# A change to a kernel

A Trainium2 kernel in raw Bass. Each change is traced through the code before it is run; then its result is given, and at the end why.

## The inputs

From the reference program:

~~~python
kernel_name = 'mk_gps_d1_gnn_r8_c8af1e'
~~~

The reference program's inputs, by name, type and shape:

~~~text
x: float32 [8192, 512]
src: int32 [131072]
dst: int32 [131072]
edge_weight: float32 [131072]
L0_gnn_weight: float32 [512, 512]
L0_mix_Wqkv: float32 [512, 1536]
L0_mix_bqkv: float32 [1536]
L0_mix_Pmat: float32 [64, 256]
L0_mix_Wproj: float32 [512, 512]
L0_mix_bproj: float32 [512]
L0_mix_W1: float32 [512, 1024]
L0_mix_b1: float32 [1024]
L0_mix_W2: float32 [1024, 512]
L0_mix_b2: float32 [512]
L0_mix_g1: float32 [512]
L0_mix_be1: float32 [512]
L0_mix_g2: float32 [512]
L0_mix_be2: float32 [512]
L0_ffn_W1: float32 [512, 512]
L0_ffn_b1: float32 [512]
L0_ffn_W2: float32 [512, 512]
L0_ffn_b2: float32 [512]
~~~

## The kernel

This version passes the check below. Parts that the changes do not touch are left out, as marked.

~~~python
import concourse.bass as bass
from concourse import mybir
from contextlib import ExitStack
F32 = mybir.dt.float32
F16 = mybir.dt.float16
I32 = mybir.dt.int32
ALU = mybir.AluOpType
ACT = mybir.ActivationFunctionType
X = mybir.AxisListType.X
P = 128
N, D, E = 8192, 512, 131072
KB = D // P
HEADS, DH, NF = 8, 64, 256
PAIRS = HEADS // 2
HID = 1024
JB = HID // P
EPS = 1e-5
KSUM_EPS = 1e-6
NT = 4
CT = NT * P
CHUNKS = N // CT
VW = DH + 1
WS = 256.0
FS = 2.0 ** 15
PARTS = ((0, 0), (0, 1), (1, 0))
MS = NT * PAIRS
BLOCKS = N // P
COLS = E // P
HALF = COLS // 2
SORT_COLS = 8
CCOLS = COLS // CHUNKS
SORT_STEPS = CCOLS // SORT_COLS
SUP = 2
SUP_EDGES = SUP * P
B1 = 1
GT = 2
GS = 5
AR = 4
SEG = -(-(E // SUP_EDGES + BLOCKS) // (CHUNKS - B1))
SEG += -SEG % AR
SUPERS = E // SUP_EDGES + BLOCKS
SEG_LAST = SUPERS - SEG * (CHUNKS - B1 - 1)
TILES = SUPERS * SUP
GROUPS = SEG * SUP // GT
GSUP = GT // SUP
MMB = 4
OHB = 4
PBD_CLEARED, EARLY_CONSTS, ALL_CONSTS = 1, 15, 26
assert GROUPS % GS == 0 and SEG % AR == 0 and SEG_LAST % AR == 0 and GT % SUP == 0
RANK_Q, RANK_K, RANK_V, RANK_E = 0, 1, (2, 3, 4), (5, 6, 7)
def order_of(uses):
    return {u: k for k, u in enumerate(uses)}
def some(name, n=4):
    return [(name, k) for k in range(n)]
def a_orders(last):
    z, x = ([], []) if last else (some("z"), some("x"))
    mm = some("q") + some("k") + some("v")
    hi = some("q") + some("k") + some("v") + z
    lo = list(hi)
    for h in range(PAIRS):
        mm += [("e", 4 * h + t) for t in range(NT)] + [("g", h)]
        hi += [("e", m - 1) for m in range(4 * h, 4 * h + NT) if m] + [("g", h)]
        for m in range(4 * h, 4 * h + NT):
            lo += ([("e", m - 2)] if m >= 2 else []) + ([("g", h - 1)] if h and m == 4 * h else [])
    lo += [("g", PAIRS - 1), ("e", MS - 2), ("e", MS - 1)] + x
    hi += [("e", MS - 1)] + x
    return order_of(mm), order_of(hi), order_of(lo), order_of(some("q") + some("k") + z + some("e", MS))
A_BODY, A_LAST = a_orders(False), a_orders(True)
MM_A = A_BODY[0]
HL_A0 = 2 * KB
HL_A = len(A_BODY[1])
HL_B0 = HL_A0 + (CHUNKS - 1) * HL_A + len(A_LAST[1])
TR_A = 2 * KB
B_STEPS = MS + 5
DOWN_AT = (1, 2, 3, B_STEPS - 1)
def b_orders(first):
    mm, tr = [], []
    for n in range(B_STEPS):
        if n < MS:
            mm.append(("e", n))
        if not first and n in DOWN_AT:
            mm.append(("down", DOWN_AT.index(n)))
        if 1 <= n <= MS:
            tr.append(("q", n - 1))
        if n >= 6 and (n - 6) % 4 == 0 and (n - 6) // 4 < NT:
            tr.append(("att", (n - 6) // 4))
        if n >= 7 and (n - 7) % 4 == 0 and (n - 7) // 4 < NT:
            mm.append(("proj", (n - 7) // 4))
    return order_of(mm + some("up", JB)), order_of(tr + some("h"))
MM_B1, TR_B = b_orders(True)
MM_B, _ = b_orders(False)
HL_BT = order_of(some("att") + some("h") + some("up", JB))
HL_B = len(HL_BT)
MM_C = order_of(some("f1") + some("f2"))
HL_CT = order_of(some("z") + some("f"))
MM_B0 = CHUNKS * len(MM_A)
MM_BB = MM_B0 + len(MM_B1) - len(MM_B)
MM_D0 = MM_BB + CHUNKS * len(MM_B)
MM_C0 = MM_D0 + NT
HL_C0 = HL_B0 + CHUNKS * HL_B
TR_B0 = CHUNKS * TR_A
TR_C0 = TR_B0 + CHUNKS * len(TR_B)
for o in (MM_A, MM_B, MM_B1, MM_C, A_BODY[3], A_LAST[3]):
    assert not len(o) % MMB
def seg_plan(count):
    plan = [2, 3, 3, 3, 2] + [1, 2, 1, 1] * 2 + [1] * 7 + [2] + [1] * KB + [0, 1] * (JB // 2)
    if count < SEG:
        plan = [0] * 6 + [1] * (B_STEPS - 7) + [2] + [0] * KB + [0] * JB
        if count == 0:
            plan = [0] * len(plan)
    plan[6] += count - sum(plan)
    assert sum(plan) == count and min(plan) >= 0
    return plan
def build(nc, x, src, dst, ew, wgT, wqkv, bqkv, pmat, wproj, bproj, w1, b1, w2, b2, g1, be1, g2, be2,
          f1T, fb1, f2T, fb2, bqkv_c, out):
    xn_d = nc.dram_tensor("xn_d", (N, D), F32).ap()
    h_d = nc.dram_tensor("h_d", (N, 2 * D), F16).ap()
    y_d = nc.dram_tensor("y_d", (N, D), F32).ap()
    agg_d = nc.dram_tensor("agg_d", (BLOCKS * P, D), F32).ap()
    qT_d = nc.dram_tensor("qT_d", (P, CHUNKS * 2 * KB * CT), F16).ap()
    slots_d = nc.dram_tensor("slots_d", (P * TILES, 3), F32).ap()
    first_d = nc.dram_tensor("first_d", (2, COLS * BLOCKS), F16).ap()
    rows = lambda a: a.rearrange("(c t p) d -> p c t d", p=P, t=NT)
    x_v, xn_v, y_v, out_v, agg_v, h_v = rows(x), rows(xn_d), rows(y_d), rows(out), rows(agg_d), rows(h_d)
    qT_v = qT_d.rearrange("p (c k) -> p c k", c=CHUNKS)
    with ExitStack() as ctx:
        def sb(name, shape, dt=F32):
            return ctx.enter_context(nc.sbuf_tensor(name, shape, dt))
        def sem(name):
            return ctx.enter_context(nc.semaphore(name))
        def layer(area, size):
            at = [0]
            def lay(*shape, dt=F32):
                n = 1
                for s in shape:
                    n *= s
                words = n if dt != F16 else n // 2
                a = area[:, at[0]:at[0] + words]
                at[0] += words
                assert at[0] <= size, at[0]
                if dt != F32:
                    a = a.bitcast(dt)
                names = "abcde"[:len(shape)]
                if len(shape) > 1:
                    a = a.rearrange(f"p ({' '.join(names)}) -> p {' '.join(names)}", **dict(zip(names, shape)))
                return a
            return at, lay
        ident = sb("ident", [P, P])
        lane_ids = sb("lane_ids", [P, P])
# ... lines 150 to 152 left out
        block_of = sb("block_of", [1, SUPERS + 1], I32)
        pbd = sb("pbd", [P, 2, 2 * NF], F16)
        kv = sb("kv", [P, HEADS, 2, VW])
        bq = sb("bq", [P, 4]); bk = sb("bk", [P, 4]); b1c = sb("b1c", [P, JB]); fb1c = sb("fb1c", [P, KB])
# ... lines 157 to 180 left out
        at, lay = layer(slots[:, :, :].rearrange("p t f -> p (t f)"), 3 * (TILES + 4))
# ... lines 182 to 185 left out
        at[0] = 0
        runs = lay(2, HALF); firstT = lay(HALF, dt=I32); hi_i = lay(HALF, dt=I32)
        ARENA = 29952
        arena = sb("arena", [P, ARENA])
        at, lay = layer(arena, ARENA)
        wqkv_s = lay(2, KB, 3 * D, dt=F16); wg_s = lay(2, KB, D, dt=F16)
        WEIGHTS_END = at[0]
# ... lines 193 to 195 left out
        kp = lay(2, 2, NT, 2 * NF, dt=F16)
# ... lines 197 to 200 left out
        at[0] = WEIGHTS_END
# ... lines 202 to 212 left out
        at[0] = 0
        qTb = lay(2, 4, CT, dt=F16); xnb = lay(NT, D)
# ... lines 215 to 221 left out
        at[0] = 0
# ... lines 223 to 229 left out
        ps = ctx.enter_context(nc.psum_tensor("ps", [P, 8, 512], F32))
# ... lines 231 to 241 left out
        S = {n: sem(n) for n in names}
# ... lines 243 to 252 left out
        SEG_CREDIT = GS * GSUP
        ACC_CREDIT = 2
        SAVED_CREDIT = AR
        OUT_CREDIT = NT
        LOADS_W = 4 + 8
        def hold(eng, s, value):
            eng.wait_ge(s, value)
            eng.sem_inc(idle, 1)
        def a_val(table, i, key, last=False):
            return i * HL_A + (HL_A0 + (A_LAST if last else A_BODY)[table][key] + 1)
        def zx_low(i, key, table=2):
            if isinstance(i, int) and i == 0:
                return order_of(some("z") + some("x"))[key] + 1
            return i * HL_A + (HL_A0 - HL_A + A_BODY[table][key] + 1)
        def b_val(i, key):
            return i * HL_B + (HL_B0 + HL_BT[key] + 1)
        def c_val(i, key):
            return i * len(HL_CT) + (HL_C0 + HL_CT[key] + 1)
        def mm_a(i, key):
            return i * len(MM_A) + (MM_A[key] + 1)
        def mm_b(i, key):
            first = isinstance(i, int) and i == 0
            return MM_B0 + MM_B1[key] + 1 if first else i * len(MM_B) + (MM_BB + MM_B[key] + 1)
        def mm_down(i, t):
            if isinstance(i, int) and i == CHUNKS - 1:
                return MM_D0 + t + 1
            return (i + 1) * len(MM_B) + (MM_BB + MM_B["down", t] + 1)
        def mm_f1(i, j):
            if isinstance(i, int) and i == 0:
                return MM_C0 + j + 1
            return i * len(MM_C) + (MM_C0 - NT + j + 1)
        def mm_f2(i, t):
            last = isinstance(i, int) and i == CHUNKS - 1
            return i * len(MM_C) + (MM_C0 + (KB if last else 2 * KB) + t + 1)
        def bank_b(i, key):
            first = isinstance(i, int) and i == 0
            return mm_bank((MM_B1 if first else MM_B)[key])
        class Chain:
            def __init__(self):
                self.base, self.n, self.i, self.per, self.first = 0, 0, None, 0, 0
            def enter(self, i, per, first=0):
                self.base += self.n
                self.i, self.per, self.first, self.n = i, per, first, 0
            def leave(self, times):
                assert self.n == self.per, (self.n, self.per)
                self.base += times * self.per
                self.i, self.n = None, 0
            def step(self, ins):
                ins.then_inc(dve_done, 1)
                self.n += 1
                return ins
            def value(self):
                if self.i is None:
                    return self.base + self.n
                return (self.i - self.first) * self.per + (self.base + self.n)
        block = ctx.enter_context(nc.Block())
        @block.sync
        def _(sp):
            cols = lambda a: a.rearrange("(p c) -> p c", p=P)
            wide = lambda w: w.rearrange("(k p) n -> p k n", p=P)
            def raw_at(start, k, n):
                return raw[:, start:start + k * n].rearrange("p (k n) -> p k n", n=n)
            sp.sem_inc(acc_saved, SAVED_CREDIT)
            sp.dma_start(srci, cols(src)).then_inc(loaded_edges, 16)
            sp.dma_start(raw_at(0, KB, 3 * D), wide(wqkv)).then_inc(loaded_w, 16)
            sp.wait_ge(slots_cleared, 1)
            sp.dma_start(slots_d.rearrange("(p t) f -> p t f", p=P), slots[:, 0:TILES, :]).then_inc(zeroed, 16)
            sp.dma_start(ewf, cols(ew)).then_inc(recs_loaded, 16)
            sp.dma_start(dsti, cols(dst)).then_inc(recs_loaded, 16)
            sp.dma_start(raw_at(KB * 3 * D, KB, D), wide(wgT)).then_inc(loaded_w, 16)
            p0 = KB * 4 * D
            sp.wait_ge(consts_made, PBD_CLEARED)
            sp.dma_start(raw[0:DH, p0:p0 + NF], pmat).then_inc(loaded_w, 16)
            sp.dma_start(raw[DH:P, p0 + NF:p0 + 2 * NF], pmat).then_inc(loaded_w, 16)
            for to, of in ((bq, bqkv_c[:, 0:4]), (bk, bqkv_c[:, 4:8]), (g1c, g1), (be1c, be1), (g2c, g2), (be2c, be2),
                           (b1c, b1), (fb1c, fb1)):
# ... lines 329 to 346 left out
            def load_first(i):
                for g in range(4):
                    w = 2 * SORT_COLS * BLOCKS
                    sp.dma_start(first[32 * g:32 * g + 2, :], first_d[:, bass.ds(i * (CCOLS * BLOCKS) + g * w, w)])\
                        .then_inc(first_loaded, 16)
# ... lines 352 to 377 left out
            sp.wait_ge(phase_done, 4)
            sp.dma_start(qTb.rearrange("p h k n -> p (h k n)"), qT_v[:, 0, :]).then_inc(qb_loaded, 16)
            sp.dma_start(xnb, xn_v[:, 0, :, :]).then_inc(xnb_loaded, 16)
            def load_q(i):
                sp.wait_ge(exp_made, (i + 1) * MS + CHUNKS * MS)
                sp.dma_start(qTb.rearrange("p h k n -> p (h k n)"), qT_v[:, (i + 1) % CHUNKS, :]).then_inc(qb_loaded, 16)
            def load_xn(i):
                sp.wait_ge(x1_made, i * NT + NT)
                sp.dma_start(xnb, xn_v[:, (i + 1) % CHUNKS, :, :]).then_inc(xnb_loaded, 16)
            def store_y(i):
                sp.wait_ge(y_made, i * NT + (NT - 1))
                sp.dma_start(y_v[:, i, 0:NT - 1, :], x1[:, 0:NT - 1, :]).then_inc(y_stored, 16)
            def store_y3(i):
                sp.wait_ge(y_made, i * NT + NT)
                sp.dma_start(y_v[:, i, NT - 1, :], y3).then_inc(y3_stored, 16)
# ... lines 393 to 411 left out
            def b_chunk(i, count):
                f1, f2, f3 = (sum(seg_plan(count)[0:n]) // AR * AR for n in (NT, MS, B_STEPS))
                flush(i, 0, f1)
                store_y(i - 1)
                flush(i, f1, f2)
                load_q(i)
                flush(i, f2, f3)
                load_xn(i)
                store_y3(i - 1)
                flush(i, f3, count)
# ... lines 422 to 424 left out
            def yx_load(i, b):
                sp.dma_start(xb[:, b, :, :], x_v[:, i, :, :]).then_inc(yx_loaded[b], 16)
                sp.dma_start(yb[:, b, :, :], y_v[:, i, :, :]).then_inc(yx_loaded[b], 16)
# ... lines 428 to 442 left out
            def agg_load(i, b):
                sp.dma_start(aggb[:, b, :, :], agg_v[:, i, :, :]).then_inc(agg_loaded[b], 16)
            def c_load(i, b):
                yx_load(i, b)
                agg_load(i, b)
            def c_store(i, b):
                sp.wait_ge(out_made, i * NT + (OUT_CREDIT + NT))
                sp.dma_start(out_v[:, i, :, :], outb[:, b, :, :]).then_inc(out_stored, 16)
                sp.wait_ge(out_stored, i * 16 + 16)
                sp.sem_inc(out_free, 1)
# ... lines 453 to 472 left out
            def const(ins):
                ins.then_inc(consts_made, 1)
                made[0] += 1
# ... lines 476 to 493 left out
            def diag(m, base):
                const(g.affine_select(out=m, in_=m, compare_op=ALU.not_equal, fill=1.0, base=base,
                                      pattern=[[-1, P]], channel_multiplier=1))
# ... lines 497 to 569 left out
            def add_x(i, b, r):
                hold(pool, yx_loaded[b], r * 32 + 32)
                g.tensor_tensor(yb[:, b, :, :], yb[:, b, :, :], xb[:, b, :, :], ALU.add).then_inc(yx_made, 1)
# ... lines 573 to 577 left out
            def add_bias(i, b):
                hold(pool, x2_made, i * NT + NT)
                if not (isinstance(i, int) and i < 2):
                    hold(pool, out_free, i - 1)
                g.tensor_tensor(outb[:, b, :, :], yb[:, b, :, :], brow[:, 0, :].unsqueeze(1).broadcast_to([P, NT, D]), ALU.add)\
                    .then_inc(x2b_made, 1)
# ... lines 584 to 595 left out
        def _(act):
            a = nc.scalar
            def weights(to, of, s, scale=WS):
                a.activation(to, of, ACT.Copy, scale=scale).then_inc(s, 1)
# ... lines 600 to 615 left out
            act.wait_ge(setup_left, 2)
            def both(t_slot, high, of, func, **kw):
                a.activation(t_slot, of, func, **kw).then_inc(tmp_made, 1)
                a.activation(high, of, func, **kw).then_inc(hi_made, 1)
            def z_high(i, k):
                act.wait_ge(tr_full, i * TR_A + (k + 1))
                both(tmp[:, k, :], hT[:, 0, k, :], ps[:, TR0 + k % 2, :], ACT.Identity, bias=be1c[:, k:k + 1],
                     scale=g1c[:, k:k + 1])
            def x_high(i, k):
                act.wait_ge(tr_full, i * TR_A + (KB + k + 1))
                a.activation(xT[:, 0, k, :], ps[:, TR0 + k % 2, :], ACT.Copy).then_inc(hi_made, 1)
            def make_z(i):
                hold(act, z_ready, i + 1)
                for t in range(NT):
                    a.activation(xz[:, t, :], xn[:, t, :], ACT.Identity, bias=shift[:, t:t + 1],
                                 scale=rstd[:, t:t + 1]).then_inc(z_made, 1)
# ... lines 632 to 636 left out
            def a_chunk(i, last=False):
                mm, hi, lo, tm = A_LAST if last else A_BODY
                tmps = list(tm)
                def slot(key):
                    u = tm[key]
                    if u >= MMB:
                        hold(act, lo_made, a_val(2, i, tmps[u - MMB], last))
                    elif isinstance(i, int) and i == 0:
                        act.wait_ge(lo_made, u + 1)
                    else:
                        hold(act, lo_made, a_val(2, i - 1, ("e", MS - MMB + u)))
                    return tmp[:, u % MMB, :]
# ... lines 649 to 651 left out
                for part, to, bias in (("q", qT, bq), ("k", kT, bk)):
                    for j in range(4):
                        s = slot((part, j))
                        act.wait_ge(mm_full, mm_a(i, (part, j)))
                        both(s, to[:, 0, j, :], mm_bank(MM_A[part, j]), ACT.Identity, bias=bias[:, j:j + 1],
                             scale=1.0 / WS)
                if not last:
                    make_z(i + 1)
                for t in range(NT):
                    act.wait_ge(mm_full, mm_a(i, ("v", t)))
                    a.activation(v[:, 0, t, :, 0:DH], mm_bank(MM_A["v", t]).rearrange("p (h e) -> p h e", e=DH),
                                 ACT.Copy, scale=1.0 / WS).then_inc(hi_made, 1)
# ... lines 664 to 669 left out
                def e_high(m):
                    act.wait_ge(exp_made, i * MS + (m + 1))
                    a.activation(kp[:, m // NT % 2, 0, m % NT, :], tmp[:, tm["e", m] % MMB, :], ACT.Copy, scale=FS)\
                        .then_inc(hi_made, 1)
                for h in range(PAIRS):
# ... lines 675 to 685 left out
                    if h == 0 and later:
                        hold(act, h_stored, i * 16)
                    act.wait_ge(mm_full, mm_a(i, ("g", h)))
                    a.activation(hb[:, h, 0, :], mm_bank(MM_A["g", h]), ACT.Copy, scale=1.0 / WS).then_inc(hi_made, 1)
                e_high(MS - 1)
# ... lines 691 to 699 left out
            def b_chunk(i):
                first = isinstance(i, int) and i == 0
                for n in range(B_STEPS):
# ... lines 703 to 709 left out
                    if 1 <= n <= MS:
                        m = n - 1
                        if m >= 2:
                            hold(act, att_full, i * MS + (m - 1))
                        act.wait_ge(tr_full, i * len(TR_B) + (TR_B0 + TR_B["q", m] + 1))
                        a.activation(qpT[:, m % 2, :, :], ps[:, TR0, :], ACT.Copy).then_inc(qpT_made, 1)
                    if ("att", (n - 6) // 4) in TR_B and (n - 6) % 4 == 0:
                        t = (n - 6) // 4
                        if t >= 2:
                            hold(act, mm_full, mm_b(i, ("proj", t - 2)))
                        act.wait_ge(tr_full, i * len(TR_B) + (TR_B0 + TR_B["att", t] + 1))
                        a.activation(attT[:, t % 2, 0, :, :], ps[:, TR0, :], ACT.Copy).then_inc(hi_made, 1)
                def slot(u):
                    if u >= MMB:
                        key = ("h", u - MMB) if u < 2 * MMB else ("up", u - 2 * MMB)
                        hold(act, lo_made, b_val(i, key))
                    elif not first:
                        hold(act, lo_made, b_val(i - 1, ("up", JB - MMB + u)))
                    return tmp_b[:, u % MMB, :]
                for k in range(KB):
                    s = slot(k)
                    act.wait_ge(tr_full, i * len(TR_B) + (TR_B0 + TR_B["h", k] + 1))
                    both(s, h2T[:, 0, k, :], ps[:, TR0 + k % 2, :], ACT.Identity, bias=be2c[:, k:k + 1], scale=g2c[:, k:k + 1])
                for j in range(JB):
                    s = slot(KB + j)
                    act.wait_ge(mm_full, mm_b(i, ("up", j)))
                    both(s, gT[:, 0, j, :], bank_b(i, ("up", j)), ACT.Gelu, bias=b1c[:, j:j + 1], scale=1.0 / WS)
            b_chunk(0)
            with act.Fori(1, CHUNKS) as i:
                b_chunk(i)
            act.wait_ge(tril_made, 2 * KB)
            act.wait_ge(mm_full, MM_D0)
            weights(flat(f1_s[:, 0]), flat(f1_raw), ffn_high)
            weights(flat(f2_s[:, 0]), flat(f2_raw), ffn_high)
            act.sem_inc(phase_done, 1)
            act.wait_ge(phase_done, 9)
            def c_chunk(i, b):
                first = isinstance(i, int) and i == 0
                for k in range(KB):
                    act.wait_ge(tr_full, i * KB + (TR_C0 + k + 1))
                    a.activation(z3T[:, 0, k, :], ps[:, Z3_BANKS[k], :], ACT.Copy).then_inc(hi_made, 1)
                for j in range(KB):
                    if not first:
                        hold(act, lo_made, c_val(i - 1, ("f", j)))
                    act.wait_ge(mm_full, mm_f1(i, j))
                    both(tmp_c[:, j, :], fT[:, b, 0, j, :], mm_bank(j), ACT.Gelu, bias=fb1c[:, j:j + 1],
                         scale=1.0 / WS)
# ... lines 757 to 762 left out
        def _(dve):
            vec = nc.vector
            ch = Chain()
            def link(ins):
                ch.step(ins)
                hold(dve, dve_done, ch.value())
            def settle():
                hold(dve, dve_done, ch.value())
            norm_at = {}
            ROOT = 3 + 3 * 3
# ... lines 773 to 793 left out
            def one_block(k, b):
                return vec.tensor_scalar(ohb[:, b, :], bucket, blkid_f[:, bass.ds(k, 1)], None, ALU.is_equal)\
                    .then_inc(onehot_made, 1)
# ... lines 797 to 803 left out
            def low(to, of, high, s, scale=WS):
                vec.scalar_tensor_tensor(to, of, scale, high, ALU.mult, ALU.subtract).then_inc(s, 1)
# ... lines 806 to 875 left out
            def statistics(of):
                for t in range(NT):
                    last = vec.bn_stats(stats[:, t, :], of[:, t, :])
                link(last)
                for t in range(NT):
                    last = vec.bn_aggr(mv[:, t, :], stats[:, t, :])
                link(last)
            def apply(to, of):
                hold(dve, dve_done, norm_at["root"])
                for t in range(NT):
                    last = vec.tensor_scalar(to[:, t, :], of[:, t, :], mv[:, t, 0:1], rstd[:, t:t + 1],
                                             ALU.subtract, ALU.mult)
                return last
            def normalise(to, of):
                statistics(of)
                for p in range(ROOT):
                    root_part(p)
                return apply(to, of)
            def norm_x(i):
                hold(dve, x_loaded, (i + 1) * 16)
                if not (isinstance(i, int) and i == 0):
                    hold(dve, xn_stored, i * 16)
                    hold(dve, tr_full, i * TR_A)
                    hold(dve, z_made, i * NT)
                normalise(xn, xz).then_inc(xn_made, 1)
                hold(dve, xn_made, i + 1)
            def norm_z(i):
                statistics(xn)
                for p in range(ROOT):
                    root_part(p)
                hold(dve, dve_done, norm_at["root"])
                vec.scalar_tensor_tensor(shift[:, :], mv[:, :, 0], -1.0, rstd[:, :], ALU.mult, ALU.mult)\
                    .then_inc(z_ready, 1)
            def rank_onehot(i, r):
                vec.tensor_tensor(
                    onehot[:, r % 2, :, :],
                    bucket[:, bass.ds(i * CCOLS + r * SORT_COLS, SORT_COLS)].unsqueeze(2)
                    .broadcast_to([P, SORT_COLS, BLOCKS]),
                    block_ids[:, :].unsqueeze(1).broadcast_to([P, SORT_COLS, BLOCKS]), ALU.is_equal)\
                    .then_inc(onehot_made, 1)
            def rank(i, r):
                hold(dve, rank_full, i * SORT_STEPS + (r + 1))
                settle()
                vec.tensor_tensor(picked, ps[:, RANK_BANK, :].rearrange("p (c b) -> p c b", b=BLOCKS),
                                  onehot[:, r % 2, :, :], ALU.mult).then_inc(rank_free, 1)
                hold(dve, rank_free, i * SORT_STEPS + (r + 2))
                ch.step(vec.tensor_reduce(pos[:, r * SORT_COLS:(r + 1) * SORT_COLS], picked, X, ALU.add))
                if r + 2 < SORT_STEPS:
                    rank_onehot(i, r + 2)
            def z_low(i, k, slot, value):
                hold(dve, hi_made, value)
                vec.tensor_tensor(hT[:, 1, k, :], tmp[:, slot, :], hT[:, 0, k, :], ALU.subtract).then_inc(lo_made, 1)
            def x_low(i, k, value):
                hold(dve, hi_made, value)
                vec.tensor_tensor(xT[:, 1, k, :], ps[:, TR0 + k % 2, :], xT[:, 0, k, :], ALU.subtract)\
                    .then_inc(lo_made, 1)
# ... lines 932 to 938 left out
            def kv_add(i, h):
                hold(dve, kv_full, i * PAIRS + (h + 1))
                to = kv[:, 2 * h:2 * h + 2, :, :].rearrange("p h c e -> p (h c e)")
                vec.scalar_tensor_tensor(to, ps[:, KV_BANK, 0:4 * VW], 1.0 / (FS * float(NF) ** 0.5), to,
                                         ALU.mult, ALU.add).then_inc(kv_free, 1)
            def a_chunk(i, last=False):
# ... lines 945 to 951 left out
                def qk_low(part, to, j):
                    hold(dve, hi_made, high((part, j)))
                    vec.tensor_tensor(to[:, 1, j, :], tmp[:, tm[part, j] % MMB, :], to[:, 0, j, :], ALU.subtract)\
                        .then_inc(lo_made, 1)
# ... lines 956 to 965 left out
                for t in range(NT):
                    hold(dve, hi_made, high(("v", t)))
                    vec.scalar_tensor_tensor(v[:, 1, t, :, 0:DH],
                                             mm_bank(MM_A["v", t]).rearrange("p (h e) -> p h e", e=DH), 1.0 / WS,
                                             v[:, 0, t, :, 0:DH], ALU.mult, ALU.subtract).then_inc(lo_made, 1)
                    if t < len(RANK_V):
                        rank(i, RANK_V[t])
# ... lines 973 to 975 left out
                def e_low(m):
                    hold(dve, hi_made, high(("e", m)))
                    vec.scalar_tensor_tensor(kp[:, m // NT % 2, 1, m % NT, :], tmp[:, tm["e", m] % MMB, :], FS,
                                             kp[:, m // NT % 2, 0, m % NT, :], ALU.mult, ALU.subtract)\
                        .then_inc(lo_made, 1)
                def g_low(h):
                    hold(dve, hi_made, high(("g", h)))
                    vec.scalar_tensor_tensor(hb[:, h, 1, :], mm_bank(MM_A["g", h]), 1.0 / WS, hb[:, h, 0, :],
                                             ALU.mult, ALU.subtract).then_inc(lo_made, 1)
# ... lines 985 to 1017 left out
            A_LINKS = 2 * (2 + ROOT) + SORT_STEPS + 2
# ... lines 1019 to 1031 left out
            def make_oh(s, b):
                for t in range(SUP):
                    c = s * SUP + t
                    w = slots16[:, bass.ds(c, 1), 2:4].rearrange("p a h -> p (a h)")
                    last = vec.scalar_tensor_tensor(
                        oh[:, b * SUP + t, :, :], lane_ids[:, :].unsqueeze(1).broadcast_to([P, 2, P]),
                        slots[:, bass.ds(c, 1), 0], w.unsqueeze(2).broadcast_to([P, 2, P]), ALU.is_equal, ALU.mult)
                last.then_inc(oh_made, 1)
            def seg_sum(i, k):
                s = (i - B1) * SEG + k
                hold(dve, seg_full, s + (SEG_CREDIT + 1))
                hold(dve, acc_saved, s + 1)
                hold(dve, acc_made, s + ACC_CREDIT)
                vec.scalar_tensor_tensor(acc[:, k % AR, :], acc[:, (k - 1) % AR, :], keep[:, bass.ds(s, 1)],
                                         ps[:, SEG0 + k % 2, :], ALU.mult, ALU.add).then_inc(acc_made, 1)
            def seg_oh(i, k):
                make_oh((i - B1) * SEG + (k + 2), k % 2)
            def seg(i, k):
                seg_sum(i, k)
                seg_oh(i, k)
# ... lines 1052 to 1076 left out
            def take_down(i, t):
                dve.wait_ge(mm_full, mm_down(i, t))
                bank = mm_bank(t) if isinstance(i, int) and i == CHUNKS - 1 else mm_bank(MM_B["down", t])
                y = x1[:, t, :] if t < NT - 1 else y3
                vec.scalar_tensor_tensor(y, bank, 1.0 / WS, y, ALU.mult, ALU.add)\
                    .then_inc(y_made, 1)
            def add_b2(i, a, b):
                hold(dve, z2_made, i * NT + b)
                to = x1[:, a:b, :]
                if b == NT:
                    to = y3.rearrange("p (t n) -> p t n", t=1)
                    if not (isinstance(i, int) and i == 0):
                        hold(dve, y3_stored, i * 16)
                link(vec.tensor_tensor(to, x1[:, a:b, :],
                                       brow[:, 1, :].unsqueeze(1).broadcast_to([P, b - a, D]), ALU.add))
            def b_chunk(i, count):
# ... lines 1093 to 1095 left out
                def fill(n):
                    for _ in range(n):
                        seg(i, done[0])
                        done[0] += 1
                for n in range(B_STEPS):
                    t_norm, at_norm = divmod(n - 8, 4)
                    def part(k):
                        if 0 <= t_norm < NT - 1:
                            norm_part(i, t_norm, 3 * at_norm + k)
# ... lines 1105 to 1120 left out
                    if n < MS:
                        dve.wait_ge(mm_full, mm_b(i, ("e", n)))
                        vec.tensor_reduce(nmax[:, n, :], bank_b(i, ("e", n)).rearrange("p (e f) -> p e f", e=2),
                                          X, ALU.max, negate=True).then_inc(max_made, 1)
# ... lines 1125 to 1130 left out
                    if n >= 8 and n % 4 == 0:
                        t = n // 4 - 2
                        u = ("proj", t)
                        if t == 0:
                            hold(dve, xb_made, i + 1)
                            if not first:
                                hold(dve, y_stored, i * 16)
                        dve.wait_ge(mm_full, mm_b(i, u))
                        vec.scalar_tensor_tensor(x1[:, t, :], bank_b(i, u), 1.0 / WS, xnb[:, t, :],
                                                 ALU.mult, ALU.add).then_inc(x1_made, 1)
# ... lines 1141 to 1180 left out
            B_LINKS = MS + 11 * NT + 2
# ... lines 1182 to 1202 left out
            def take_sum(i, b, r):
                hold(dve, yx_made, i + 1)
                hold(dve, agg_loaded[b], r * 16 + 16)
                for t in range(NT):
                    vec.tensor_tensor(yb[:, b, t, :], aggb[:, b, t, :], yb[:, b, t, :], ALU.add).then_inc(x2_made, 1)
                hold(dve, x2_made, i * NT + NT)
                statistics(yb[:, b, :, :])
            def put_z3(i, b, first=False):
                if not first:
                    hold(dve, tr_full, i * KB + TR_C0)
                apply(z3, yb[:, b, :, :]).then_inc(z3_made, 1)
                hold(dve, z3_made, i + 1)
            def z3_low(i):
                for k in range(KB):
                    hold(dve, hi_made, c_val(i, ("z", k)))
                    vec.tensor_tensor(z3T[:, 1, k, :], ps[:, Z3_BANKS[k], :], z3T[:, 0, k, :], ALU.subtract)\
                        .then_inc(lo_made, 1)
            def f_low(i, b, j):
                hold(dve, hi_made, c_val(i, ("f", j)))
                vec.tensor_tensor(fT[:, b, 1, j, :], tmp_c[:, j, :], fT[:, b, 0, j, :], ALU.subtract)\
                    .then_inc(lo_made, 1)
            def put_out(i, b, t):
                if t == 0:
                    hold(dve, x2b_made, i + 1)
                hold(dve, mm_full, mm_f2(i, t))
                vec.scalar_tensor_tensor(outb[:, b, t, :], ps[:, F2_BANKS[t], :], 1.0 / WS,
                                         outb[:, b, t, :], ALU.mult, ALU.add).then_inc(out_made, 1)
            def c_chunk(i, b, r):
                z3_low(i + 1)
                take_sum(i + 2, b, r + 1)
                for p in range(ROOT):
                    root_part(p)
                    if p % 3 == 1:
                        f_low(i + 1, 1 - b, p // 3)
                    if p == ROOT - 3:
                        put_out(i, b, 0)
                put_z3(i + 2, b)
                for t in range(1, NT):
                    put_out(i, b, t)
            def alone(i, b, first=False):
                take_sum(i, b, 0)
                for p in range(ROOT):
                    root_part(p)
                put_z3(i, b, first)
            C_LINKS = 2 + ROOT
# ... lines 1248 to 1250 left out
            for j in range(KB):
                f_low(0, 0, j)
            with dve.Fori(0, CHUNKS // 2 - 1) as r:
                ch.enter(r, 2 * C_LINKS)
                c_chunk(2 * r, 0, r)
                c_chunk(2 * r + 1, 1, r)
            ch.leave(CHUNKS // 2 - 1)
            z3_low(CHUNKS - 1)
            for j in range(KB):
                f_low(CHUNKS - 1, 1, j)
            for i in range(CHUNKS - 2, CHUNKS):
                for t in range(NT):
                    put_out(i, i % 2, t)
        @block.tensor
        def _(pe):
            mm, tr = nc.tensor.matmul, nc.tensor.transpose
            def mm3(bank, pairs, start=True):
                n = len(pairs) * len(PARTS)
                c = 0
                for lhs, rhs in pairs:
                    for p, q in PARTS:
                        ins = mm(bank, lhs[p], rhs[q], start=start and c == 0, stop=c == n - 1)
                        c += 1
                return ins
            pe.wait_ge(consts_made, EARLY_CONSTS)
            pe.wait_ge(onehot_made, 2)
            mm(ps[:, RANK_BANK, :], pick[:, 0:P], ohb[:, 0, 0:HALF], start=True, stop=False)
            with pe.Fori(0, BLOCKS // OHB) as r:
                for b in range(OHB):
                    if b % 2 == 0:
                        hold(pe, onehot_made, OHB * r + (b + 2))
                    for h in range(2):
                        last = mm(ps[:, RANK_BANK, :], pick[:, bass.ds((P - h * BLOCKS - b) - OHB * r, P)],
                                  ohb[:, b, h * HALF:(h + 1) * HALF], start=False, stop=False)
                    last.then_inc(counted, 1)
            mm(ps[:, RANK_BANK, :], pick[:, 0:P], ohb[:, 0, 0:HALF], start=False, stop=True).then_inc(counted, 1)
            pe.wait_ge(consts_made, ALL_CONSTS)
            pe.wait_ge(dve_setup, 1)
            mm(ps[:, 6, 0:1], samehalf, tot[:, 0:1], start=True, stop=True)
            mm(ps[:, 5, 0:1], otherhalf, tot[:, 0:1], start=True, stop=True).then_inc(pe_setup, 1)
            pe.wait_ge(dve_setup, 2)
            mm(ps[:, 4, 0:1], upto[0:BLOCKS, :], supn[0:BLOCKS, 0:1], start=True, stop=True).then_inc(pe_setup, 1)
            pe.wait_ge(dve_setup, 3)
            half = SUPERS // 2
            for h in range(2):
                mm(ps[:, 2 + h, 0:half], ones16[0:BLOCKS, :], passed[0:BLOCKS, h * half:(h + 1) * half],
                   start=True, stop=True)
            for k in range(KB):
                last = tr(ps[:, 0, k * P:(k + 1) * P], firstf[:, k * P:(k + 1) * P], ident[:, :])
            last.then_inc(pe_setup, 1)
            pe.wait_ge(setup_left, 2)
            pe.sem_inc(seg_full, SEG_CREDIT)
            def transposes(bank, of, k):
                for t in range(NT):
                    last = tr(bank[:, t * P:(t + 1) * P], of[:, t, k * P:(k + 1) * P], ident[:, :])
                last.then_inc(tr_full, 1)
            def z_transposes(i, first=False):
                pe.wait_ge(z_made, i * NT + NT)
                for k in range(KB):
                    if k < 2 and not first:
                        pe.wait_ge(lo_made, zx_low(i - 1, ("x", k + 2)))
                    elif k >= 2:
                        pe.wait_ge(hi_made, zx_low(i, ("z", k - 2), 1))
                    transposes(ps[:, TR0 + k % 2, :], xz, k)
            def x_transposes(i, blocks):
                for k in blocks:
                    if k < 2:
                        pe.wait_ge(hi_made, zx_low(i, ("z", k + 2), 1))
                    else:
                        pe.wait_ge(lo_made, zx_low(i, ("x", k - 2)))
                    transposes(ps[:, TR0 + k % 2, :], xn, k)
            def rank(i, r):
                pe.wait_ge(onehot_made, i * SORT_STEPS + (BLOCKS + r + 1))
                pe.wait_ge(rank_free, i * SORT_STEPS + (r + 1))
                if r == 0:
                    pe.wait_ge(first_loaded, i * 64 + 64)
                g, w = 32 * (r // 2), SORT_COLS * BLOCKS
                mm(ps[:, RANK_BANK, :], below[:, :], onehot[:, r % 2, :, :].rearrange("p c b -> p (c b)"),
                   start=True, stop=False)
                mm(ps[:, RANK_BANK, :], hilo[g:g + 2, :], first[g:g + 2, r % 2 * w:(r % 2 + 1) * w],
                   start=False, stop=True).then_inc(rank_full, 1)
            def kv_product(i, h, last):
                pe.wait_ge(lo_made, a_val(2, i, ("e", h * NT + NT - 1), last))
                pe.wait_ge(kv_free, i * PAIRS + (h + 1))
                for r in range(4):
                    e = r // 2
                    ins = mm3(ps[:, KV_BANK, r * VW:(r + 1) * VW],
                              [([kp[:, h % 2, p, t, r * P:(r + 1) * P] for p in range(2)],
                                [v[:, p, t, 2 * h + e, :] for p in range(2)]) for t in range(NT)])
                ins.then_inc(kv_full, 1)
            def a_bank(key, i, last):
                u = MM_A[key]
                j = i
                if u < MMB:
                    if isinstance(i, int) and i == 0:
                        return mm_bank(u)
                    j = i - 1
                name, k = list(MM_A)[(u - MMB) % len(MM_A)]
                late = last and u >= MMB
                if name in ("q", "k"):
                    pe.wait_ge(hi_made, a_val(1, j, (name, k), late))
                elif name in ("v", "g"):
                    pe.wait_ge(lo_made, a_val(2, j, (name, k), late))
                else:
                    pe.wait_ge(exp_made, j * MS + (k + 1))
                return mm_bank(u)
            def a_chunk(i, last=False):
                pe.wait_ge(lo_made, zx_low(i, ("z", KB - 1)))
                both = lambda w, *rest: [w[(slice(None), p) + rest] for p in range(2)]
                al = slice(None)
                for part, off in (("q", 0), ("k", D)):
                    for j in range(4):
                        bank = a_bank((part, j), i, last)
                        mm3(bank, [(both(wqkv_s, k, slice(off + j * P, off + (j + 1) * P)), both(hT, k, al))
                                   for k in range(KB)]).then_inc(mm_full, 1)
                        if part == "q" and j == 1:
                            rank(i, RANK_Q)
                        if part == "k" and j == 3:
                            rank(i, RANK_K)
                for t in range(NT):
                    bank = a_bank(("v", t), i, last)
                    mm(bank, minus[:, :], bv2[:, :], start=True, stop=False)
                    mm3(bank, [(both(hT, k, slice(t * P, (t + 1) * P)), both(wqkv_s, k, slice(2 * D, 3 * D)))
                               for k in range(KB)], start=False).then_inc(mm_full, 1)
                    if t < len(RANK_V):
                        rank(i, RANK_V[t])
                if not last:
                    z_transposes(i + 1)
                pe.wait_ge(lo_made, a_val(2, i, ("k", 3), last))
                for h in range(PAIRS):
                    for t in range(NT):
                        bank = a_bank(("e", NT * h + t), i, last)
                        mm3(bank, [(both(kT, h, slice(t * P, (t + 1) * P)), both(pbd, al))]).then_inc(mm_full, 1)
                    if h == 0:
                        pe.wait_ge(lo_made, zx_low(i, ("x", KB - 1)))
                    bank = a_bank(("g", h), i, last)
                    mm3(bank, [(both(xT, k, slice(h * P, (h + 1) * P)), both(wg_s, k, al)) for k in range(KB)])\
                        .then_inc(mm_full, 1)
                    if h < len(RANK_E):
                        rank(i, RANK_E[h])
                    if 1 <= h < PAIRS - 1:
                        kv_product(i, h - 1, last)
                if not last:
                    x_transposes(i + 1, range(0, 2))
                kv_product(i, PAIRS - 2, last)
                if not last:
                    x_transposes(i + 1, range(2, KB))
                kv_product(i, PAIRS - 1, last)
            z_transposes(0, first=True)
            x_transposes(0, range(KB))
            a_chunk(0)
            with pe.Fori(1, CHUNKS - 1) as i:
                a_chunk(i)
            a_chunk(CHUNKS - 1, last=True)
            pe.sem_inc(phase_done, 1)
            pe.wait_ge(phase_done, 4)
            both = lambda w, *rest: [w[(slice(None), p) + rest] for p in range(2)]
            al = slice(None)
            def seg(i, k):
                s = (i - B1) * SEG + k
                gr = k // GSUP
                if k % GSUP == 0:
                    pe.wait_ge(gathered[gr % GS], (i - B1) * (16 * GT * GROUPS // GS) + (gr // GS + 1) * 16 * GT)
                pe.wait_ge(oh_made, s + 1)
                pe.wait_ge(acc_made, s + 1)
                mm3(ps[:, SEG0 + k % 2, :],
                    [([oh[:, k % 2 * SUP + t, p, :] for p in range(2)],
                      [ring[:, gr % GS, k % GSUP * SUP + t, p * D:(p + 1) * D] for p in range(2)])
                     for t in range(SUP)]).then_inc(seg_full, 1)
            def down(i, t, bank):
                mm3(bank, [(both(gT, j, slice(t * P, (t + 1) * P)), both(w2_s, j, al)) for j in range(JB)])\
                    .then_inc(mm_full, 1)
            def b_chunk(i, count):
                first = isinstance(i, int) and i == 0
# ... lines 1425 to 1427 left out
                def fill(n):
                    for _ in range(n):
                        seg(i, done[0])
                        done[0] += 1
                def take(key):
                    u = table[key]
                    if u < MMB:
                        if not first:
                            pe.wait_ge(hi_made, b_val(i - 1, ("up", JB - MMB + u)))
                        return mm_bank(u)
                    name, k = list(table)[u - MMB]
                    if name == "e":
                        pe.wait_ge(exp_made, i * MS + (CHUNKS * MS + k + 1))
                    elif name == "down":
                        pe.wait_ge(y_made, i * NT + (k + 1 - NT))
                    elif name == "proj":
                        pe.wait_ge(x1_made, i * NT + (k + 1))
                    else:
                        pe.wait_ge(hi_made, b_val(i, ("up", k)))
                    return mm_bank(u)
                def take_tr(key):
                    name, k = key
                    if name == "h" and k >= 2:
                        pe.wait_ge(hi_made, b_val(i, ("h", k - 2)))
                    if name == "h":
                        if k == 0:
                            pe.wait_ge(lo_made, b_val(i, ("att", NT - 1)))
                        return ps[:, TR0 + k % 2, :]
                    if TR_B[key] == 0:
                        if not first:
                            pe.wait_ge(hi_made, b_val(i - 1, ("h", 2)))
                    else:
                        name, k = list(TR_B)[TR_B[key] - 1]
                        if name == "q":
                            pe.wait_ge(qpT_made, i * MS + (k + 1))
                        else:
                            pe.wait_ge(lo_made, b_val(i, ("att", k)))
                    return ps[:, TR0, :]
                pe.wait_ge(qb_loaded, i * 16 + 16)
                for n in range(B_STEPS):
                    if n < MS:
                        t, h = n // PAIRS, n % PAIRS
                        bank = take(("e", n))
                        mm3(bank, [(both(qTb, h, slice(t * P, (t + 1) * P)), both(pbd, al))]).then_inc(mm_full, 1)
                    if not first and n in DOWN_AT[:-1]:
                        if n == DOWN_AT[0]:
                            pe.wait_ge(lo_made, b_val(i - 1, ("up", JB - 1)))
                        down(i - 1, DOWN_AT.index(n), take(("down", DOWN_AT.index(n))))
                    fill(min(1, todo[n]))
                    if 1 <= n <= MS:
                        m = n - 1
                        pe.wait_ge(exp_made, i * MS + (CHUNKS * MS + m + 1))
                        bank = take_tr(("q", m))
                        for r in range(4):
                            ins = tr(bank[:, r * P:(r + 1) * P], qp[:, m % 2, r * P:(r + 1) * P], ident[:, :])
                        ins.then_inc(tr_full, 1)
                    fill(max(0, todo[n] - 1))
                    if not first and n == DOWN_AT[-1]:
                        down(i - 1, NT - 1, take(("down", NT - 1)))
                    if 2 <= n < MS + 2:
                        m = n - 2
                        pe.wait_ge(qpT_made, i * MS + (m + 1))
                        if m >= 1:
                            pe.wait_ge(att_made, i * MS + m)
                        h = m % PAIRS
                        for e in range(2):
                            for c in range(2):
                                ins = mm(att_out[:, e, :], qpT[:, m % 2, e * 2 + c, :], kv[:, 2 * h + e, c, :],
                                         start=(c == 0), stop=(c == 1))
                        ins.then_inc(att_full, 1)
                    if n >= 6 and (n - 6) % 4 == 0 and (n - 6) // 4 < NT:
                        t = (n - 6) // 4
                        pe.wait_ge(att_made, i * MS + (t * PAIRS + PAIRS))
                        bank = take_tr(("att", t))
                        for k in range(KB):
                            ins = tr(bank[:, k * P:(k + 1) * P], att[:, t % 2, k * P:(k + 1) * P], ident[:, :])
                        ins.then_inc(tr_full, 1)
                    if n >= 7 and (n - 7) % 4 == 0 and (n - 7) // 4 < NT:
                        t = (n - 7) // 4
                        pe.wait_ge(lo_made, b_val(i, ("att", t)))
                        mm3(take(("proj", t)),
                            [([attT[:, t % 2, p, k, :] for p in range(2)], both(wproj_s, k, al)) for k in range(KB)])\
                            .then_inc(mm_full, 1)
                pe.wait_ge(z2_made, i * NT + NT)
                for k in range(KB):
# ... lines 1513 to 1515 left out
                for j in range(JB):
                    mm3(take(("up", j)), [(both(w1_s, k, slice(j * P, (j + 1) * P)), both(h2T, k, al))
                                          for k in range(KB)]).then_inc(mm_full, 1)
                    fill(todo[B_STEPS + KB + j])
            b_chunk(0, 0)
# ... lines 1521 to 1528 left out
            def first_product(i, first=False):
# ... lines 1530 to 1535 left out
                for j in range(KB):
                    pe.wait_ge(lo_made, c_val(i, ("z", j)))
                    if not first:
                        pe.wait_ge(hi_made, c_val(i - 1, ("f", j)))
                        if j < 2:
                            pe.wait_ge(out_made, i * NT + (OUT_CREDIT - NT + j - 1))
                    mm3(mm_bank(j), [(both(f1_s, k, slice(j * P, (j + 1) * P)), both(z3T, k, al))
                                     for k in range(j + 1)]).then_inc(mm_full, 1)
            def second_product(i, b):
                pe.wait_ge(lo_made, c_val(i, ("f", KB - 1)))
                for t in range(NT):
# ... lines 1547 to 1551 left out
                    for k in range(KB):
                        for c, (p, q) in enumerate(PARTS):
                            ins = mm(bank[:, k * P:D], fT[:, b, p, k, t * P:(t + 1) * P], f2_s[:, q, k, k * P:D],
                                     start=(k == 0 and c == 0), stop=(k == KB - 1 and c == len(PARTS) - 1))
                    ins.then_inc(mm_full, 1)
            first_product(0, first=True)
            with pe.Fori(0, CHUNKS // 2 - 1) as r:
# ... lines 1559 to 1564 left out
def kernel(x, src, dst, edge_weight, L0_gnn_weight, L0_mix_Wqkv, L0_mix_bqkv, L0_mix_Pmat, L0_mix_Wproj, L0_mix_bproj,
# ... lines 1566 to 1569 left out
    from concourse.bass_utils import run_bass_kernel_spmd
    def cols(a):
        return np.asarray(a).reshape(-1, P).T
    given = {"x": x, "src": src, "dst": dst, "ew": edge_weight, "wgT": np.asarray(L0_gnn_weight).T,
# ... lines 1574 to 1580 left out
    for name, a in given.items():
        a = np.ascontiguousarray(a)
        arrays["in_" + name] = a
        aps[name] = nc.dram_tensor("in_" + name, a.shape, mybir.dt.from_np(a.dtype), kind="ExternalInput").ap()
    out = nc.dram_tensor("out", (N, D), F32, kind="ExternalOutput").ap()
# ... lines 1586 to 1589 left out
~~~

## The check

Each version is built for the chip and then run in the instruction-level simulator with its race detector on. The run must end, and the outputs must be finite and agree with the reference within bounds. A version can fail by a data race, a semaphore race, a deadlock, NaN or inf, wrong values, a read of memory that it has not written, or a refusal by the build. The simulator fills memory that was never written with NaN and refuses most reads of bytes that still belong to an earlier tile.

## Change 1, to the kernel above

~~~diff
--- before.py
+++ after.py
@@ -1272,6 +1272,15 @@
                         ins = mm(bank, lhs[p], rhs[q], start=start and c == 0, stop=c == n - 1)
                         c += 1
                 return ins
+            def features(banks, lhs):
+                for tt in range(2):
+                    for c, (p, q) in enumerate(PARTS):
+                        for e in range(2):
+                            rows = slice(e * DH, (e + 1) * DH)
+                            ins = mm(banks[e][:, tt * NF:(tt + 1) * NF], lhs(tt, rows, p),
+                                     pbd[rows, q, e * NF:(e + 1) * NF], start=c == 0, stop=c == len(PARTS) - 1)
+                            if tt and c == len(PARTS) - 1:
+                                ins.then_inc(mm_full, 1)
             pe.wait_ge(consts_made, EARLY_CONSTS)
             pe.wait_ge(onehot_made, 2)
             mm(ps[:, RANK_BANK, :], pick[:, 0:P], ohb[:, 0, 0:HALF], start=True, stop=False)
@@ -1333,9 +1342,9 @@
                 pe.wait_ge(lo_made, a_val(2, i, ("e", h * NT + NT - 1), last))
                 pe.wait_ge(kv_free, i * PAIRS + (h + 1))
                 for r in range(4):
-                    e = r // 2
+                    e, at = r // 2, r % 2 * P
                     ins = mm3(ps[:, KV_BANK, r * VW:(r + 1) * VW],
-                              [([kp[:, h % 2, p, t, r * P:(r + 1) * P] for p in range(2)],
+                              [([kp[:, h % 2, p, t // 2 * 2 + e, t % 2 * NF + at:t % 2 * NF + at + P] for p in range(2)],
                                 [v[:, p, t, 2 * h + e, :] for p in range(2)]) for t in range(NT)])
                 ins.then_inc(kv_full, 1)
             def a_bank(key, i, last):
@@ -1378,9 +1387,9 @@
                     z_transposes(i + 1)
                 pe.wait_ge(lo_made, a_val(2, i, ("k", 3), last))
                 for h in range(PAIRS):
-                    for t in range(NT):
-                        bank = a_bank(("e", NT * h + t), i, last)
-                        mm3(bank, [(both(kT, h, slice(t * P, (t + 1) * P)), both(pbd, al))]).then_inc(mm_full, 1)
+                    for t in range(0, NT, 2):
+                        banks = [a_bank(("e", NT * h + t + e), i, last) for e in range(2)]
+                        features(banks, lambda tt, rows, p: kT[rows, p, h, (t + tt) * P:(t + tt + 1) * P])
                     if h == 0:
                         pe.wait_ge(lo_made, zx_low(i, ("x", KB - 1)))
                     bank = a_bank(("g", h), i, last)
~~~

### Trace

1. The hunks in diff order.
 - Hunk one adds `features(banks, lhs)`: matmuls with 64 contraction rows, `kT` rows against one diagonal block of `pbd`, into column halves of two PSUM banks, with `mm_full` increments.
 - Hunk two changes the `kp` slice read in `kv_product`: the third index and the columns.
 - Hunk three replaces the per-`t` `mm3` over `pbd` in `a_chunk` by pairs. Two `a_bank` calls are made first, then one `features` call.

2. Names. `rows` is assigned inside `features`, so it is local there and does not touch the outer lambda `rows`. `at` in `kv_product` is local and is bound before its use. The lambda captures `t` and `h` and runs inside the same trip. `both` and `al` keep their other uses. Nothing fails in the Python.

3. Operand shapes. `kT[rows, p, h, (t + tt) * P:...]` is [64, 128], with the index order that `both(kT, h, slice)` had. `pbd[rows, q, e * NF:(e + 1) * NF]` is [64, 256], and the output is [128, 256] fp32, 1 KiB in one bank. Both operands start at partition 0 for e=0 and 64 for e=1. The Trainium skill page on TensorE takes the row position from where the operands start and allows 0/32/64/96, so both are legal.

4. Is the value the same? `pmat` is loaded to `raw[0:DH, p0:p0 + NF]` and `raw[DH:P, p0 + NF:p0 + 2 * NF]`, so `pbd` is block diagonal. Rows 0-63 carry columns 0-255 and rows 64-127 carry 256-511. The old product added only zeros from the other block. `PARTS` pairs `kT` part p with `pbd` part q as `mm3` did. Each (token tile, head) gets the same three products of 256 features.

5. Where do they land? For h=0, t=0, bank e of the pair holds head e: token tile 0 in columns 0-255, tile 1 in 256-511. For t=2 the banks hold tiles 2 and 3. The key is m = 4h + t + e, so `e_high(m)` and `e_low(m)` write `kp[:, m // NT % 2, ., m % NT, :]` with index t+e.
 `kv_product` for tile T reads index `t // 2 * 2 + e`, columns `t % 2 * NF + at`. T=0, r=0 gives index 0, columns 0-127. T=1, r=1 gives index 0, columns 384-511. T=2, r=2 gives index 3, columns 0-127. T=3, r=3 gives index 3, columns 384-511. Each is the head e=r//2 of tile T, paired with `v[:, p, t, 2 * h + e, :]`. The write and read maps agree.

6. Does an elementwise consumer depend on the old meaning of the halves? The exponent itself is in left-out lines of `a_chunk` on the ACT and possibly the DVE side. The printed `e_high` and `e_low` are uniform over the tile. The fully printed PE `a_chunk` has no product forming a per-token key norm. A per-half maximum like the one in `b_chunk` would still see 256 features of one token and one head. The printed lines show no dependence.

7. Written bits. In one bank, tt=0 runs c=0..2, with `start` at c=0 and `stop` at c=2, before tt=1 starts. The second `start` clears bits over the whole bank, which the PSUM page says leaves data intact. The tt=0 half is already complete and gets no further accumulation, so it keeps its sum. The tt=1 half overwrites and then adds twice. Interleaving over e is between different banks, so no open group loses its bits.

8. Can two row tiles meet in a bank? Row tile 0 writes `banks[0]` and row tile 64 writes `banks[1]`. For h=0 the uses are u=12,13 (banks 0,1), then 14,15 (banks 2,3); `g0` is 16. For h=1: 17,18 are banks 1,2 and 19,20 are banks 3,0. For h=3: 27,28 are banks 3,0 and 29,30 are banks 1,2. Consecutive uses modulo `MMB` always differ. When a later pair puts the other row tile into a bank, `a_bank` has waited for that bank's former contents to be consumed, which itself followed `mm_full`. The row-tile collision warning on the PSUM page is therefore met by separate banks.

9. Semaphore counts. At tt=1, c=2 the two matmuls each do `ins.then_inc(mm_full, 1)`, e=0 first. Two pairs per h give four, as before, so `mm_a(i, ("e", m))` keeps its number. Does the count for e=0 arrive with its bank done? Its last matmul carries it, and the TensorE page states that matmuls complete in program order even across row tiles. When ACT starts on `banks[0]`, the only remaining matmul writes `banks[1]`. All `mm_full` increments still come from PE.

10. Can the hoisted wait deadlock? The second `a_bank` now precedes the first tile's matmuls.
 - h=0: e0,e1 wait for v0,v1 low; e2,e3 for v2,v3 low. All v matmuls were issued earlier, and the ranks between the DVE's v steps were issued in the same PE loop.
 - h=1: e4,e5 wait for `exp_made` of e1,e2. e6,e7 wait for e3 and the low of g0. The `lo` table puts g0 after e2, at m=4, and before e3. The `hi` table puts g0 after e2 on ACT. Neither position names e6.
 - h=3: e12,e13 wait for exp of e9,e10; e14,e15 for e11 and g2. g2's low is at m=12, after e10 low, and e12 has already been issued with e13.
 Is a missing DVE line able to require e6 before g0's low? The left-out lines are not printed; the table order, with low two steps behind, gives no such need. `rank` and `kv_product` keep their place on PE between h trips. No cycle follows.

11. Loop boundaries. For i=0 the e keys have u ≥ 12, so the j=i branch applies, and `late` for the last chunk picks `A_LAST`'s value for waits as before. The last pair is m=14,15, followed by g3. The next chunk's q0..q3 wait, through `a_bank`, for the last four uses of the previous one, e13, e14, e15 and g3, all still counted.

12. Reads and orders of `kT` and `kp`. The wait `a_val(2, i, ("k", 3), last)` still precedes the h loop, so high and low of all four k blocks are ready, both row halves included. `kv_product` still waits for the low of `("e", h * NT + NT - 1)`, the last of four in order, before reading any index of its slot; the new slice stays inside 512 columns. The slot's release goes by `kv_full`, still posted on the last matmul. `pbd` was ready for the old product in the same place.

13. Weighing: the riskiest access is the paired write through two row tiles, closed by `banks[e]` always being two distinct banks, and the remapped `kp` read, closed by m % NT = t+e matching `t // 2 * 2 + e`. The remaining doubt lies in the unprinted exponent lines. The forecast is that the version passes.

Verdict before the run: it passes the check (chance of passing: 87 in 100).

### Result

The version passed the check. It also gave the right result on a Trainium2 chip.

## Why change 1 passed

A near version failed with a data race:

~~~text
PsumBankConflict: PSUM bank conflict (core 0): PE WRITE(ps) and the earlier PE WRITE(ps) both use PSUM bank 0, partitions 0-31, and nothing orders them: the earlier instruction is PE instruction #350 and engine PE is only synchronized with PE instructions through #337. PSUM collision: two Tensor Engine matmuls from different row tiles (stationary operands at SBUF partitions 0 and 64, tiling mode 64x128) write the same PSUM bank quadrant (partitions 0-127 and 0-127) without ordering. The PE array runs different row tiles of one tiling mode concurrently; on trn2 this is NRT error 1004 (PSUM_COLLISION) at 4 or more fp32 columns per matmul and silently wrong sums at 1-2 columns.
[cut]
~~~

From that version to this one (the hunks that bear on the fault; 2 others are left out):

~~~diff
--- before.py
+++ after.py
@@ -1274,12 +1274,11 @@
                 return ins
             def features(banks, lhs):
-                n = len(PARTS)
-                for swap in range(2):
+                for tt in range(2):
                     for c, (p, q) in enumerate(PARTS):
-                        for u in range(2):
-                            e = u ^ swap
-                            rows, cols = slice(e * DH, (e + 1) * DH), slice(e * NF, (e + 1) * NF)
-                            ins = mm(banks[u][:, cols], lhs(u, rows)[p], pbd[rows, q, cols], start=c == 0, stop=c == n - 1)
-                            if swap and c == n - 1:
+                        for e in range(2):
+                            rows = slice(e * DH, (e + 1) * DH)
+                            ins = mm(banks[e][:, tt * NF:(tt + 1) * NF], lhs(tt, rows, p),
+                                     pbd[rows, q, e * NF:(e + 1) * NF], start=c == 0, stop=c == len(PARTS) - 1)
+                            if tt and c == len(PARTS) - 1:
                                 ins.then_inc(mm_full, 1)
             pe.wait_ge(consts_made, EARLY_CONSTS)
@@ -1344,7 +1343,7 @@
                 pe.wait_ge(kv_free, i * PAIRS + (h + 1))
                 for r in range(4):
-                    e = r // 2
+                    e, at = r // 2, r % 2 * P
                     ins = mm3(ps[:, KV_BANK, r * VW:(r + 1) * VW],
-                              [([kp[:, h % 2, p, t, r * P:(r + 1) * P] for p in range(2)],
+                              [([kp[:, h % 2, p, t // 2 * 2 + e, t % 2 * NF + at:t % 2 * NF + at + P] for p in range(2)],
                                 [v[:, p, t, 2 * h + e, :] for p in range(2)]) for t in range(NT)])
                 ins.then_inc(kv_full, 1)
@@ -1390,6 +1389,6 @@
                 for h in range(PAIRS):
                     for t in range(0, NT, 2):
-                        banks = [a_bank(("e", NT * h + t + u), i, last) for u in range(2)]
-                        features(banks, lambda u, rows: [kT[rows, p, h, (t + u) * P:(t + u + 1) * P] for p in range(2)])
+                        banks = [a_bank(("e", NT * h + t + e), i, last) for e in range(2)]
+                        features(banks, lambda tt, rows, p: kT[rows, p, h, (t + tt) * P:(t + tt + 1) * P])
                     if h == 0:
                         pe.wait_ge(lo_made, zx_low(i, ("x", KB - 1)))
~~~

The place most likely to break was two 64-row matmul streams running through different row tiles of the array. `features` sends head e from partitions `e * DH` onward to `banks[e][:, tt * NF:(tt + 1) * NF]`. Within a pair, row tile 0 writes only the first bank and row tile 64 only the second. The pair's keys are consecutive, so the banks differ. A later change of row tile in a bank waits in `a_bank` for the old contents to be consumed.

The near version wrote `banks[u][:, cols]` with `e = u ^ swap`. With swap 0, `banks[0]` gets rows from partition 0; with swap 1 it gets rows from partition 64, in other columns and with no wait between. The message names exactly that: stationary operands at partitions 0 and 64, bank 0, unordered. The first key pair of `a_chunk` is the likely site, since its first use is 12, bank 0. The message does not name the loop.

The rule is in both the message and the PSUM page: different row tiles of one tiling mode may not write one bank quadrant at once, and here disjoint columns did not help.

Keeping one head per bank changes what each `kp` slot holds. `t // 2 * 2 + e` with `t % 2 * NF + at` reads it back correctly.

The trace in hindsight. The forecast was right. Step 8 decided it, by giving each row tile its own bank, and step 5 closed the remapped `kp` read. Recounted: e0 to e3 are uses 12 to 15, e4 to e7 are 17 to 20, and e12 to e15 are 27 to 30. The waits of step 10 fall on v0 to v3, then e1, e2, e3, g0, then e9, e10, e11, g2, as stated. Step 6 rested on left-out exponent lines, step 10 on missing DVE lines, and step 4's zero blocks on an unprinted clear of the part of `raw` from which `pbd` is made. The pass settles these three doubts for the simulator, and the chip's right result settles the values there.

To carry over. When a full-height matmul is split into 64-row products of one tiling mode that run in different row tiles, check that no two row tiles write the same PSUM bank quadrant until a wait or an explicit drain intervenes. Then check that every later reader follows the new bank layout.
